# A change to a kernel

A Trainium2 kernel in raw Bass. Each change is traced through the code before it is run; then its result is given, and at the end why.

## The inputs

From the reference program:

~~~python
kernel_name = 'mk_metaformer_d4_conv_nhwc128_r4_2532b5'
~~~

The reference program's inputs, by name, type and shape:

~~~text
x: float32 [1, 128, 128, 32]
L0_conv_ln_in_w: float32 [32]
L0_conv_ln_in_b: float32 [32]
L0_conv_Wga: float32 [32, 32]
L0_conv_bga: float32 [32]
L0_conv_Wla: float32 [32, 32]
L0_conv_bla: float32 [32]
L0_conv_Wgb: float32 [32, 32]
L0_conv_bgb: float32 [32]
L0_conv_Wlb: float32 [32, 32]
L0_conv_blb: float32 [32]
L0_conv_ln_o_w: float32 [32]
L0_conv_ln_o_b: float32 [32]
L0_conv_Wgo: float32 [32, 32]
L0_conv_bgo: float32 [32]
L0_conv_Wlo: float32 [32, 32]
L0_conv_blo: float32 [32]
L0_ffn_gate_w: float32 [16, 32]
L0_ffn_gate_b: float32 [16]
L0_ffn_weight1: float32 [16, 33, 128]
L0_ffn_weight2: float32 [16, 129, 32]
L1_conv_mask: float32 [1, 128, 128]
L1_conv_w_ap: float32 [32, 32]
L1_conv_b_ap: float32 [32]
L1_conv_w_ag: float32 [32, 32]
L1_conv_b_ag: float32 [32]
L1_conv_w_bp: float32 [32, 32]
L1_conv_b_bp: float32 [32]
L1_conv_w_bg: float32 [32, 32]
L1_conv_b_bg: float32 [32]
L1_conv_w_g: float32 [32, 32]
L1_conv_b_g: float32 [32]
L1_conv_w_z: float32 [32, 32]
L1_conv_b_z: float32 [32]
L1_conv_ln_in_w: float32 [32]
L1_conv_ln_in_b: float32 [32]
L1_conv_ln_out_w: float32 [32]
L1_conv_ln_out_b: float32 [32]
L1_ffn_W: float32 [32, 32]
L1_ffn_V: float32 [32, 32]
L1_ffn_gamma: float32 [32]
L1_ffn_beta: float32 [32]
L2_conv_W: float32 [9, 32, 32]
L2_ffn_W: float32 [32, 32]
L2_ffn_V: float32 [32, 32]
L2_ffn_gamma: float32 [32]
L2_ffn_beta: float32 [32]
L3_conv_norm_g: float32 [32]
L3_conv_norm_b: float32 [32]
L3_conv_w1: float32 [32, 64]
L3_conv_b1: float32 [64]
L3_conv_w2: float32 [32, 64]
L3_conv_b2: float32 [64]
L3_conv_wg: float32 [32, 32]
L3_conv_bg: float32 [32]
L3_conv_onorm_g: float32 [32]
L3_conv_onorm_b: float32 [32]
L3_conv_wo: float32 [32, 32]
L3_conv_bo: float32 [32]
L3_ffn_router_w: float32 [32, 8]
L3_ffn_router_b: float32 [8]
L3_ffn_expert_w: float32 [8, 32, 32]
L3_ffn_expert_b: float32 [8, 32]
~~~

## The kernel

This version passes the check below. Parts that the changes do not touch are left out, as marked.

~~~python
from contextlib import ExitStack
import concourse.bass as bass
from concourse import mybir
from concourse.alu_op_type import AluOpType as ALU
F32 = mybir.dt.float32
I32 = mybir.dt.int32
BF16 = mybir.dt.bfloat16
ACT = mybir.ActivationFunctionType
AX = mybir.AxisListType
N = 128
C = 32
G, S = 4, 32
NC = N * C
GC = G * C
BANK = 512
Q = 8
LAG = 2
LOADS = 4
SQ = S // Q
E0, K0, H0 = 16, 8, 128
SEG = N // E0
SEGI = N // SEG
SEGT = SEGI * N
E3 = 8
SLOTS = 4
HALF_ROWS = G * C // 2
TAPS = 9
CHUNK = 16
WARM = 12
ROUNDS = ((CHUNK - WARM, WARM, 0), (0, CHUNK, WARM))
STEPS = WARM + CHUNK
STREAMS = 2
NCH = NC // CHUNK
NS = NCH // STREAMS
NCH_N = N // CHUNK
NS_N = NCH_N // STREAMS
STREAM_ORDER = ((0, 1), (1, 0))
ROWCH = N // CHUNK
ROWS_S = ROWCH // STREAMS
GENERAL_ROUNDS = G * NCH - 1
GENERAL_SCANS = ROWCH - 1
EPS, EPS_C = 1e-5, 1e-6
TRIS = ("L0", "L1", "L3")
POOL_CONSTS = 11
DVE_CONSTS = 12
PAR_FIRST = 16 * 2
PAR_LOADS = 16 * 4
SCAN_COPIES = 36
FAR = 1.0e30
FIXED_TOL = 2.0 ** -22
SCAN_TOL = 2.0 * FIXED_TOL
PAR = {}
# ... lines 53 to 62 left out
NPAR = _at
ROW = {}
# ... lines 65 to 69 left out
NROW = _at
class Stage:
    def __init__(self, name, src, dst, scratch, eps, e2):
        self.name, self.s, self.at = name, {}, {}
        self.src, self.dst, self.scratch = src, dst, scratch
        self.eps, self.e2 = eps, e2
        self.ready = None
        self.function = None
        self.banks_free = []
        self.outputs_of = None
        self.wbank = self.wcol = 0
def build(nc, x_d, par_d, row_d, mask_d, w1_d, w2_d, w2l_d, out_d):
    with ExitStack() as ctx:
        def sb(name, shape, dt=F32):
            return ctx.enter_context(nc.sbuf_tensor(name, shape, dt))
        def sem(name):
            return ctx.enter_context(nc.semaphore(name))
        XR = sb("x_rows", [N, NC])
        XC = sb("x_cols", [N, NC])
        Z = sb("z", [N, NC])
        SQR = sb("squares", [N, NC])
        ZT = sb("z_t", [GC, S, N])
        AB = sb("ab", [N, 2 * NC])
        BT = ZT
        GATE = sb("gate", [N, NC])
        SIG = sb("sig", [N, SLOTS, 2 * GC])
        TMP = sb("tmp", [N, 2, 2 * BANK])
        par = sb("par", [GC, NPAR])
        row = sb("row", [1, NROW])
        mask = sb("mask", [N, N])
        stats = sb("stats", [N, 4, N])
        moments = sb("moments", [N, Q, SQ * G, 3])
        ident = sb("ident", [N, N])
        d32 = sb("d32", [N, C])
        d16 = sb("d16", [N, E0])
# ... lines 105 to 125 left out
        PSUM = ctx.enter_context(nc.psum_tensor("psum", [N, 8 * BANK], F32))
        def bank(b, cols=BANK, n=1):
            return PSUM[:, b * BANK:b * BANK + (n - 1) * BANK + cols]
        def blocks(t):
            return t[:, 0:NC].rearrange("p (g s c) -> p g s c", g=G, s=S)
        def pcol(name, rows=GC):
            a, n = PAR[name]
            return par[0:rows, a:a + n]
        def prow(name):
            a, n = ROW[name]
            return row[0:1, a:a + n]
        ABt = AB[:, :].rearrange("p (a c n) -> p a c n", a=2, c=C)
        x_in = [sem(f"x_in{q}") for q in range(LOADS)]
        par_first = sem("par_first")
        par_in = sem("par_in")
        out_stored = sem("out_stored")
        const_pool = sem("const_pool")
        const_dve = sem("const_dve")
        const_act = sem("const_act")
        X_LOADED = [[(x_in[q * LOADS // Q], 16 * G)] for q in range(Q)]
        families = {
# ... lines 147 to 158 left out
        def stage(name, kinds, own="", src=None, dst=None, scratch=None, eps=0, e2=0.0):
            L = Stage(name, src, dst, scratch, eps, e2)
# ... lines 161 to 173 left out
        def wait_all(eng, levels):
            for s, v in levels:
                eng.wait_ge(s, v)
# ... lines 177 to 180 left out
        r1 = stage("R1", "scale turn rec", "g_ps g_y0 g_y1 g_edge_ps g_edge g_turned", src=XC, eps=1, e2=0.0)
# ... lines 182 to 185 left out
        r2 = stage("R2", "scale turn rec", "g_ps g_y0 g_y1 g_edge_ps g_edge g_turned", src=XC, eps=1, e2=0.0)
# ... lines 187 to 194 left out
        r1.ready = x_chunks(t1)
# ... lines 196 to 198 left out
        r2.ready = [turned(v2)] * Q
        t3.ready = x_chunks(r2)
        f3.ready = x_chunks(t3)
        for L in (t0, t1, t3, f3):
            L.function = ACT.Sigmoid
        f0.function = ACT.Exp
        f0.outputs_of, r1.outputs_of = t0, t1
# ... lines 206 to 208 left out
        def ln_parts():
            return [stats[:, k, :].rearrange("p (q s g) -> p q s g", q=Q, g=G) for k in (0, 3)]
        def ln_moment(q, k):
            return moments[:, q, :, k].rearrange("p (s g) -> p s g", g=G)
        def over_c(t):
            return t.unsqueeze(3).to_broadcast([N, SQ, G, C])
        def by_block(t):
            return t[:, 0:NC].rearrange("p (s g c) -> p s g c", g=G, s=S)
        LN_STEPS = Q + LAG
        def last_channel(L):
            return C - 1 if "one" in L.s else C
        def ln_dve_step(dve, L, u):
            X4 = by_block(L.src) if L is sc else blocks(L.src).rearrange("p g s c -> p s g c")
            Z4 = by_block(Z)
            STD, RSTD = ln_parts()
            q, before = u, u - 1
            if 0 <= q < Q:
                wait_all(dve, L.ready[q])
                for s in range(SQ):
                    for g in range(0, G, 2):
                        k = s * G + g
                        m = dve.bn_stats(moments[:, q, k:k + 2, :].rearrange("p k m -> p (k m)"),
                                         X4[:, SQ * q + s, g:g + 2, :].rearrange("p g c -> p c g"))
                m.then_inc(L.s["moments"], 1)
            if 0 <= before < Q:
                r, c = slice(SQ * before, SQ * u), last_channel(L)
                dve.wait_ge(L.s["std"], L.at["std"] + before + 1)
                dve.reciprocal(RSTD[:, before], STD[:, before]).then_inc(L.s["rstd"], 1)
                if "centred" not in L.s:
                    return
                dve.wait_ge(L.s["moments"], L.at["moments"] + before + 1)
                dve.tensor_tensor(Z4[:, r, :, 0:c], X4[:, r, :, 0:c],
                                  ln_moment(before, 1).unsqueeze(3).to_broadcast([N, SQ, G, c]), ALU.subtract)\
                    .then_inc(L.s["centred"], 1)
        def ln_act_step(act, L, u):
            STD, _ = ln_parts()
            q = u
            if 0 <= q < Q:
                act.wait_ge(L.s["moments"], L.at["moments"] + q + 1)
                act.activation(STD[:, q], ln_moment(q, 2), ACT.Sqrt, bias=eps[:, L.eps:L.eps + 1],
                               scale=(1.0 + L.e2) / C).then_inc(L.s["std"], 1)
                if q == Q - 1 and L.function is not None:
                    warm_table(act, L.function)
            q = u - LAG
            if 0 <= q < Q:
                act.wait_ge(L.s["zt_ps"], L.at["zt_ps"] + q + 1)
                dst = ZT[:, 4 * q:4 * q + 4, :]
                if L is sc:
                    dst = RIN[:, :, 4 * q:4 * q + 4].rearrange("p i n -> p n i")
                if L is r1 or L is r2:
                    dst = ZTIME[:, :, 4 * q:4 * q + 4].rearrange("p n s -> p s n")
                act.activation(dst, bank(q % 2).rearrange("p (s n) -> p s n", s=4), ACT.Copy).then_inc(L.s["zt"], 1)
        def ln_pool_step(pool, L, u):
            q = u - 1
            if 0 <= q < Q:
                Z4, r, c = by_block(Z), slice(SQ * q, SQ * (q + 1)), last_channel(L)
                if "centred" in L.s:
                    pool.wait_ge(L.s["centred"], L.at["centred"] + q + 1)
                    values = Z4
                else:
                    values = blocks(L.src).rearrange("p g s c -> p s g c")
                if "one" in L.s:
                    pool.memset(Z4[:, r, :, c:], 1.0).then_inc(L.s["one"], 1)
                pool.wait_ge(L.s["rstd"], L.at["rstd"] + q + 1)
                _, RSTD = ln_parts()
                pool.tensor_tensor(Z4[:, r, :, 0:c], values[:, r, :, 0:c],
                                   RSTD[:, q].unsqueeze(3).to_broadcast([N, SQ, G, c]), ALU.mult).then_inc(L.s["z"], 1)
        def ln_dve(dve, L):
            for u in range(LN_STEPS):
                ln_dve_step(dve, L, u)
        def ln_act(act, L):
            warm_table(act, ACT.Sqrt)
            act.wait_ge(const_pool, POOL_CONSTS)
            for u in range(LN_STEPS):
                ln_act_step(act, L, u)
        def ln_pool(pool, L):
            for u in range(LN_STEPS):
                ln_pool_step(pool, L, u)
        warmed = [0]
        def warm_table(act, function):
            k = warmed[0]
            warmed[0] += 1
            if k == 0:
                act.wait_ge(const_pool, POOL_CONSTS)
            act.activation(warm_out[:, k:k + 1], onesf[0:1, 0:1], function)
        def turn_pe(pe, L, b, src, ps="zt_ps", act="zt_act", dve="zt_dve"):
            if b >= 2:
                pe.wait_ge(L.s[dve if b % 2 else act], L.at[dve if b % 2 else act] + b // 2)
            for k in range(4):
                m = pe.transpose(bank(b % 2)[:, k * N:(k + 1) * N], src(4 * b + k), ident[:, :])
            m.then_inc(L.s[ps], 1)
        def turn_copy(eng, L, b, dst, done, ps="zt_ps"):
            eng.wait_ge(L.s[ps], L.at[ps] + b + 1)
            if b % 2:
                eng.tensor_copy(dst, bank(b % 2)).then_inc(L.s[done], 1)
            else:
                eng.activation(dst, bank(b % 2), ACT.Copy).then_inc(L.s[done], 1)
        AS_FREED = [6, 7, 2, 3, 4, 5]
        def wait_output_read(pe, L, b):
            T = L.outputs_of
            if T is not None and b % 2 == 0 and b < 6:
                pe.wait_ge(T.s["o_mul"], T.at["o_mul"] + S // 4 - 2 + b // 2)
        def block_of(t):
            return lambda s: t[:, s * GC:(s + 1) * GC]
        def turn_z_pe(pe, L, b):
            pe.wait_ge(L.s["z"], L.at["z"] + b + 1)
            if "one" in L.s:
                pe.wait_ge(L.s["one"], L.at["one"] + b + 1)
            if b >= 2:
                pe.wait_ge(L.s["zt"], L.at["zt"] + b - 1)
            for k in range(4):
                m = pe.transpose(bank(b % 2)[:, k * N:(k + 1) * N], block_of(Z)(4 * b + k), ident[:, :])
            m.then_inc(L.s["zt_ps"], 1)
        def turn_all_z_pe(pe, L):
            for b in range(S // 4):
                turn_z_pe(pe, L, b)
        def consts_pool(pool):
            pool.memset(ident[:, :], 0.0).then_inc(const_pool, 1)
            pool.wait_ge(const_pool, 1)
            pool.affine_select(out=ident[:, :], in_=ident[:, :], compare_op=ALU.not_equal, fill=1.0, base=0,
                               pattern=[[-1, N]], channel_multiplier=1).then_inc(const_pool, 1)
            pool.memset(shift[:, :], 0.0).then_inc(const_pool, 1)
# ... lines 331 to 339 left out
        def consts_dve(dve):
            dve.wait_ge(const_pool, POOL_CONSTS)
            i3 = ident[:, :]
            dve.tensor_reduce(d32[:, :], i3.rearrange("p (g c) -> p c g", g=G), AX.X, ALU.add).then_inc(const_dve, 1)
            dve.tensor_reduce(m4[:, :], i3.rearrange("p (g c) -> p g c", g=G), AX.X, ALU.add).then_inc(const_dve, 1)
            dve.tensor_reduce(d16[:, :], i3.rearrange("p (s e) -> p e s", e=E0), AX.X, ALU.add).then_inc(const_dve, 1)
            dve.tensor_reduce(m8[:, :], i3.rearrange("p (s e) -> p s e", e=E0), AX.X, ALU.add).then_inc(const_dve, 1)
            dve.wait_ge(const_dve, 4)
            g_c = [N, G, C]
            dve.tensor_scalar(cent[:, :].rearrange("p (g c) -> p g c", g=G), m4[:, :].unsqueeze(2).to_broadcast(g_c),
                              -1.0 / C, None, ALU.mult).then_inc(const_dve, 1)
            dve.wait_ge(const_dve, 5)
            dve.tensor_tensor(cent[:, :], cent[:, :], ident[:, :], ALU.add).then_inc(const_dve, 1)
            dve.tensor_scalar(same32[:, :, :], d32[:, :].unsqueeze(1).to_broadcast(g_c), 1.0 / G, None, ALU.mult)\
                .then_inc(const_dve, 1)
# ... lines 355 to 358 left out
            dve.wait_ge(const_dve, 10)
            dve.tensor_tensor(fold[:, :], fold[:, :], ident[:, :], ALU.add).then_inc(const_dve, 1)
            dve.tensor_tensor(m2[:, :], m4[:, 0:2], m4[:, 2:4], ALU.add).then_inc(const_dve, 1)
        def fold_biases(pe, out, w, b, lnb_at=None, w0=None):
            pe.matmul(out, fold[:, :], w, start=True, stop=False)
            if lnb_at is not None:
                pe.matmul(out, lnb_at, w0, start=False, stop=False)
            return pe.matmul(out, last[0:1, :, :], b, start=False, stop=True)
        def by_groups(w, k):
            shape = [GC, k, G, C]
            return w.rearrange("p (k c) -> p k c", k=k).unsqueeze(2).to_broadcast(shape), \
                m4[:, :].unsqueeze(1).unsqueeze(3).to_broadcast(shape)
        TRI_W = 4
        def tri_weights1_dve(dve, L):
            l, sm = L.name, L.s["w_half"]
            dve.tensor_scalar(scaled[l][:, :], pcol(f"{l}_w"), pcol(f"{l}_lnw"), None, ALU.mult).then_inc(sm, 1)
            dve.tensor_scalar(wotmp[l][:, GC:], pcol(f"{l}_wo"), pcol(f"{l}_low"), None, ALU.mult).then_inc(sm, 1)
            dve.tensor_scalar(lnb_at[l][:, :], last[:, :, :].rearrange("p g c -> p (g c)"), pcol(f"{l}_lnb", C), None,
                              ALU.mult).then_inc(sm, 1)
            dve.wait_ge(sm, L.at["w_half"] + 2)
            dve.tensor_tensor(wotmp[l][:, 0:GC].rearrange("p (g c) -> p g c", g=G),
                              wotmp[l][:, GC:].unsqueeze(1).to_broadcast([GC, G, C]),
                              m4[:, :].unsqueeze(2).to_broadcast([GC, G, C]), ALU.mult).then_inc(sm, 1)
        def tri_weights2_dve(dve, L):
            l, sm = L.name, L.s["w_dve"]
            dve.wait_ge(L.s["w_pe"], L.at["w_pe"] + 1)
            dve.wait_ge(const_dve, DVE_CONSTS)
            dve.tensor_tensor(wp[l][:, :, :], bank(L.wbank)[:, 0:5 * C].unsqueeze(1).to_broadcast([GC, 2, 5 * C]),
                              m2[:, :].unsqueeze(2).to_broadcast([GC, 2, 5 * C]), ALU.mult).then_inc(sm, 1)
            dve.tensor_copy(bo[l][:, :], bank(L.wbank)[:, 160:192]).then_inc(sm, 1)
            dve.tensor_copy(wo[l][:, 0, :], bank(L.wbank)[:, 192:320]).then_inc(sm, 1)
            dve.tensor_copy(wo[l][:, 1, :], cent[:, :]).then_inc(sm, 1)
            if L is t0:
                dve.tensor_copy(gate_cent[:, :], bank(L.wbank)[:, 320:320 + E0]).then_inc(f0.s["w_gate"], 1)
        def tri_weights_pe(pe, L):
            l = L.name
            pe.wait_ge(const_dve, DVE_CONSTS)
            pe.wait_ge(L.s["w_half"], L.at["w_half"] + TRI_W)
            pe.matmul(bank(L.wbank)[:, 160:192], pcol(f"{l}_lob", C).to_broadcast([C, N]), pcol(f"{l}_wo", C),
                      start=True, stop=False)
            pe.matmul(bank(L.wbank)[:, 160:192], onesf[:, :], prow(f"{l}_bo"), start=False, stop=True)
            pe.matmul(bank(L.wbank)[:, 192:320], cent[:, :], wotmp[l][:, 0:GC], start=True, stop=True)
            if L is t0:
                pe.matmul(bank(L.wbank)[:, 320:320 + E0], cent[:, :], pcol("gate"), start=True, stop=True)
            fold_biases(pe, bank(L.wbank)[:, 0:5 * C], scaled[l][:, :], prow(f"{l}_b"), lnb_at[l][:, :], pcol(f"{l}_w", C))\
                .then_inc(L.s["w_pe"], 1)
        TRI_LN = 5
        KB = [2, 3, 4, 5]
        def slot_bank(s):
            return 2 * ((s + 1) % SLOTS)
        def slot(s):
            o = slot_bank(s) * BANK
            return PSUM[:, o:o + 2 * BANK].rearrange("p (h f) -> p h f", h=2)[:, :, 0:2 * 5 * C]\
                .rearrange("p h (g w) -> p h g w", g=2)
        def tri_pe(pe, L):
            l = L.name
            def project(s):
                pe.wait_ge(L.s["zt"], L.at["zt"] + (s // 4 + 1 if s < SLOTS - 1 else S // 4))
                if s >= SLOTS:
                    pe.wait_ge(L.s["lin"], L.at["lin"] + s - SLOTS + 1)
                for h in range(2):
                    rows = slice(h * HALF_ROWS, (h + 1) * HALF_ROWS)
                    m = pe.matmul(bank(slot_bank(s) + h, 2 * 5 * C), ZT[rows, s, :], wp[l][rows, :, :],
                                  start=True, stop=True)
                m.then_inc(L.s["proj"], 1)
# ... lines 424 to 450 left out
            def out_project(b):
                pe.wait_ge(L.s["kt"], L.at["kt"] + b + 1)
                if b >= 3:
                    pe.wait_ge(L.s["o_mul"], L.at["o_mul"] + b - 2)
                for k in range(4):
                    for h in range(2):
                        rows = slice(h * HALF_ROWS, (h + 1) * HALF_ROWS)
                        m = pe.matmul(o_bank(b)[:, h, k, :, :], ZT[rows, 4 * b + k, :], wo[l][rows, :, rows],
                                      start=True, stop=True)
                m.then_inc(L.s["o_ps"], 1)
            pe.wait_ge(L.s["k_act"], L.at["k_act"] + 4)
            pe.wait_ge(L.s["k_dve"], L.at["k_dve"] + 4)
            for b in range(S // 4):
                if b >= 2:
                    pe.wait_ge(L.s["kt"], L.at["kt"] + b - 1)
                for k in range(4):
                    m = pe.transpose(bank(b % 2)[:, k * N:(k + 1) * N], block_of(Z)(4 * b + k), ident[:, :])
                m.then_inc(L.s["kt_ps"], 1)
                if b >= 1:
                    out_project(b - 1)
            out_project(S // 4 - 1)
        def o_bank(b):
            o = (2 + 2 * (b % 3)) * BANK
            return PSUM[:, o:o + 2 * BANK].rearrange("p (h s w f) -> p h s w f", h=2, s=4, w=2)
        def k_copy(eng, L, b):
            eng.wait_ge(L.s["k_ps"], L.at["k_ps"] + b + 1)
            out = Z[:, :].rearrange("p (s g c) -> p c g s", g=G, c=C)[:, 4 * b:4 * b + 4]
            src = bank(KB[b % 4]).rearrange("p (c g s) -> p c g s", c=4, g=G)
            if b % 2:
                eng.tensor_copy(out, src).then_inc(L.s["k_dve"], 1)
            else:
                eng.activation(out, src, ACT.Copy).then_inc(L.s["k_act"], 1)
        def tri_act(act, L, after):
            for s in range(S):
                act.wait_ge(L.s["proj"], L.at["proj"] + s + 1)
                act.activation(GATE[:, s * GC:(s + 1) * GC].rearrange("p (h g c) -> p h g c", h=2, g=2),
                               slot(s)[:, :, :, 4 * C:], ACT.Sigmoid).then_inc(L.s["gate"], 1)
                if s >= SLOTS:
                    act.wait_ge(L.s["lin"], L.at["lin"] + s - SLOTS + 1)
                act.activation(SIG[:, s % SLOTS, :].rearrange("p (h g w) -> p h g w", h=2, g=2),
                               slot(s)[:, :, :, 0:2 * C], ACT.Sigmoid).then_inc(L.s["sig"], 1)
            if L is t0:
                for b in range(0, C // 4, 2):
                    turn_copy(act, L, b, BT[:, 4 * b:4 * b + 4, :], "bt_act", "bt_ps")
            warm_table(act, ACT.Sqrt)
            for b in range(0, C // 4, 2):
                k_copy(act, L, b)
            def out_square(b):
                act.wait_ge(L.s["o_ps"], L.at["o_ps"] + b + 1)
                act.activation(SQR[:, b * BANK:(b + 1) * BANK].rearrange("p (s h f) -> p h s f", s=4, h=2),
                               o_bank(b)[:, :, :, 1, :], ACT.Square).then_inc(L.s["o_sq"], 1)
            def out_deviation(b):
                act.wait_ge(L.s["o_sum"], L.at["o_sum"] + b + 1)
                act.activation(stats[:, 0, 16 * b:16 * b + 16], stats[:, 2, 16 * b:16 * b + 16], ACT.Sqrt,
                               bias=eps[:, 1:2], scale=1.0 / C).then_inc(L.s["o_std"], 1)
            for t in range(TRI_LN + LN_STEPS if after else S // 4 + 2):
                if t < S // 4:
                    act.wait_ge(L.s["kt_ps"], L.at["kt_ps"] + t + 1)
                    act.activation(ZT[:, 4 * t:4 * t + 4, :], bank(t % 2), ACT.Copy).then_inc(L.s["kt"], 1)
                if 1 <= t <= S // 4:
                    out_square(t - 1)
                if 2 <= t < S // 4 + 2:
                    out_deviation(t - 2)
                if after:
                    ln_act_step(act, after, t - TRI_LN)
        def to_ab(s):
            return AB[:, :].rearrange("p (w g s) -> p g s w", g=G, s=S)[:, :, s, :]
        def gate_bias(eng, L, b):
            cols = slice(b * BANK, (b + 1) * BANK)
            eng.wait_ge(L.s["gate"], L.at["gate"] + 4 * b + 4)
            eng.tensor_tensor(L.scratch[:, cols].rearrange("p (n c) -> p n c", c=C),
                              GATE[:, cols].rearrange("p (n c) -> p n c", c=C),
                              bo[L.name][:, :].unsqueeze(1).to_broadcast([N, 16, C]), ALU.mult)\
                .then_inc(L.s["xg"], 1)
        def add_x(eng, L, b):
            x = L.scratch[:, b * BANK:(b + 1) * BANK].rearrange("p (s g c) -> p s g c", s=4, g=G)
            eng.wait_ge(L.s["xg"], L.at["xg"] + b + 1)
            eng.tensor_tensor(x, x, blocks(L.src)[:, :, 4 * b:4 * b + 4, :].rearrange("p g s c -> p s g c"), ALU.add)\
                .then_inc(L.s["xb"], 1)
        def masked_product(dve, s):
            for g in range(G):
                w = slice(g * 2 * C, (g + 1) * 2 * C)
                m = dve.scalar_tensor_tensor(out=to_ab(s)[:, g, :], in0=slot(s)[:, g // 2, g % 2, 2 * C:4 * C],
                                             scalar=mask[:, g * S + s:g * S + s + 1], in1=SIG[:, s % SLOTS, w],
                                             op0=ALU.mult, op1=ALU.mult)
            m.then_inc(t1.s["lin"], 1)
        def tri_dve(dve, L, after):
            for s in range(S):
# ... lines 539 to 542 left out
                else:
                    dve.tensor_tensor(to_ab(s).rearrange("p (h g) w -> p h g w", h=2), slot(s)[:, :, :, 2 * C:4 * C], sig,
                                      ALU.mult).then_inc(L.s["lin"], 1)
            if L is t0:
                for b in range(1, C // 4, 2):
                    turn_copy(dve, L, b, BT[:, 4 * b:4 * b + 4, :], "bt_dve", "bt_ps")
# ... lines 549 to 551 left out
            for b in range(1, C // 4, 2):
                k_copy(dve, L, b)
                if L is t0 and b == 1:
                    rec_weights1_dve(dve, r1)
                if L is t0 and b == 3:
                    rec_weights1_dve(dve, r2)
            if L is t0:
                f0_weights_dve(dve)
            def out_sum(b):
                dve.wait_ge(L.s["o_sq"], L.at["o_sq"] + b + 1)
                dve.tensor_reduce(stats[:, 2, 16 * b:16 * b + 16],
                                  SQR[:, b * BANK:(b + 1) * BANK].rearrange("p (n c) -> p n c", c=C), AX.X, ALU.add)\
                    .then_inc(L.s["o_sum"], 1)
            def out_inverse(b):
                dve.wait_ge(L.s["o_std"], L.at["o_std"] + b + 1)
                dve.reciprocal(stats[:, 3, 16 * b:16 * b + 16], stats[:, 0, 16 * b:16 * b + 16]).then_inc(L.s["o_rstd"], 1)
            def out_gate(b):
                dve.wait_ge(L.s["o_rg"], L.at["o_rg"] + b + 1)
                if b >= 2:
                    dve.wait_ge(L.s["done"], L.at["done"] + b - 1)
                dve.tensor_tensor(TMP[:, b % 2, 0:BANK].rearrange("p (s h f) -> p h s f", s=4, h=2),
                                  o_bank(b)[:, :, :, 0, :],
                                  GATE[:, b * BANK:(b + 1) * BANK].rearrange("p (s h f) -> p h s f", s=4, h=2), ALU.mult)\
                    .then_inc(L.s["o_mul"], 1)
            for t in range(TRI_LN + LN_STEPS if after else S // 4 + 4):
# ... lines 577 to 584 left out
        def tri_pool(pool, L, after):
            X4 = blocks(L.src)
            XB = L.scratch
# ... lines 588 to 608 left out
        def turn_x_pe(pe, V):
            src = V.src[:, :].rearrange("p (n c) -> p c n", c=C)
            wait_all(pe, V.ready)
            for b in range(C // 4):
                if b >= 4:
                    pe.wait_ge(V.s["dve" if b % 2 else "act"], V.at["dve" if b % 2 else "act"] + b // 2 - 1)
                for k in range(4):
                    m = pe.transpose(bank(b % 4)[:, k * N:(k + 1) * N], src[:, 4 * b + k, :], ident[:, :])
                m.then_inc(V.s["ps"], 1)
        def turn_x_copy(eng, V, odd):
            dst = V.dst[:, :].rearrange("p (n c) -> p c n", c=C)
            for b in range(odd, C // 4, 2):
                eng.wait_ge(V.s["ps"], V.at["ps"] + b + 1)
                src = bank(b % 4).rearrange("p (c n) -> p c n", c=4)
                if odd:
                    eng.tensor_copy(dst[:, 4 * b:4 * b + 4, :], src).then_inc(V.s["dve"], 1)
                else:
                    eng.activation(dst[:, 4 * b:4 * b + 4, :], src, ACT.Copy).then_inc(V.s["act"], 1)
        LOG = AB[:, 0:SEGT + K0]
        REPL = AB[:, SEGT + K0:2 * (SEGT + K0)]
        PROB = SQR[:, 0:SEGT]
        WGT = SQR[:, SEGT:2 * SEGT]
        WT = GATE[:, 0:SEGI * N].rearrange("p (i f) -> p i f", i=SEGI)
        PM = TMP[:, 0, 0:SEG * C].rearrange("p (s c) -> p s c", s=SEG)
# ... lines 633 to 643 left out
        def f0_weights_dve(dve):
            v = gw[:, :, :].rearrange("p q (b r e) -> p q b r e", b=G, r=2)
            dve.wait_ge(f0.s["w_gate"], f0.at["w_gate"] + 1)
            for q in range(2):
                dve.tensor_tensor(v[:, q, :, q, :], gate_cent[:, :].unsqueeze(1).to_broadcast([GC, G, E0]),
                                  m4[:, :].unsqueeze(2).to_broadcast([GC, G, E0]), ALU.mult).then_inc(f0.s["w_dve"], 1)
        def f0_pe(pe):
            L = f0
# ... lines 652 to 674 left out
            def pool_rows(b):
                name = "wt_dve" if b % 2 else "wt_act"
                pe.wait_ge(L.s[name], L.at[name] + b // 2 + 1)
                for i in range(4 * b, 4 * b + 4):
                    m = pe.matmul(bank(7)[:, 128:128 + SEG * C], WT[:, i, :], zi[:, i], start=(i == 0), stop=(i == SEGI - 1))
                return m
# ... lines 681 to 707 left out
            pe.wait_ge(L.s["plt"], L.at["plt"] + 2)
            pe.matmul(bank(6)[:, 352:352 + C], o2[:, :, :], ident[0:C, 0:C], start=True, stop=True).then_inc(L.s["outm_ps"], 1)
            pe.wait_ge(L.s["outm"], L.at["outm"] + 1)
            for V, count in ((t1, TRI_W), (t3, TRI_W), (f3, 2), (r1, 1), (r2, 1)):
# ... lines 712 to 720 left out
        def f0_act(act):
            L = f0
# ... lines 723 to 738 left out
        def f0_pool(pool):
            pool.memset(LOG[:, SEGT:], -FAR).then_inc(f0.s["pad"], 1)
            pool.wait_ge(f0.s["pad"], 1)
            pool.memset(hid[C:C + 1, 0, :], 1.0).then_inc(f0.s["pad"], 1)
            pool.wait_ge(f0.s["pad"], 2)
        def f0_dve(dve):
            L = f0
            for b in range(4):
                dve.wait_ge(L.s["lg_act"], L.at["lg_act"] + b + 1)
                dve.max(best[:, b * K0:(b + 1) * K0], LOG[:, b * BANK:(b + 1) * BANK]).then_inc(L.s["best"], 1)
            dve.wait_ge(L.s["best"], L.at["best"] + 4)
            dve.max(top[:, 0, :], best[:, :]).then_inc(L.s["top"], 1)
# ... lines 751 to 769 left out
            dve.wait_ge(L.s["mk"], L.at["mk"] + 1)
            dve.tensor_reduce(top[:, 1, :], seg.rearrange("p s k -> p k s"), AX.X, ALU.add).then_inc(L.s["sel"], 1)
            dve.wait_ge(L.s["sel"], L.at["sel"] + 1)
            dve.tensor_tensor(top[:, 2, :], top[:, 1, :], top[:, 0, :], ALU.mult).then_inc(L.s["sel"], 1)
            dve.tensor_scalar(top[:, 3, :], top[:, 1, :], -1.0, FAR, ALU.add, ALU.mult).then_inc(L.s["sel"], 1)
            dve.wait_ge(L.s["sel"], L.at["sel"] + 3)
            dve.tensor_tensor(top[:, 4, :], top[:, 2, :], top[:, 3, :], ALU.add).then_inc(L.s["sel"], 1)
            dve.wait_ge(L.s["sel"], L.at["sel"] + 4)
            dve.match_replace(out=REPL, in_to_replace=top[:, 4, :], in_values=LOG, imm_value=-3.0 * FAR)\
# ... lines 779 to 802 left out
            dve.wait_ge(L.s["pl"], L.at["pl"] + 1)
            dve.tensor_reduce(pool32[:, :], PM.rearrange("p s c -> p c s"), AX.X, ALU.add).then_inc(L.s["pl"], 1)
            dve.wait_ge(L.s["pl"], L.at["pl"] + 2)
            dve.tensor_reduce(small[:, 7:8], pool32[:, :], AX.X, ALU.add).then_inc(L.s["pl"], 1)
            dve.wait_ge(L.s["pl"], L.at["pl"] + 3)
            dve.tensor_scalar(pool32[:, :], pool32[:, :], float(C), small[:, 7:8], ALU.mult, ALU.subtract)\
# ... lines 809 to 812 left out
            dve.tensor_tensor(o2[:, :, :], bank(6)[0:C, 320:320 + E0].unsqueeze(1).to_broadcast([C, SEG, E0]),
                              w2l[:, :].unsqueeze(1).to_broadcast([C, SEG, E0]), ALU.add).then_inc(L.s["plt"], 1)
            dve.wait_ge(L.s["outm_ps"], L.at["outm_ps"] + 1)
            dve.scalar_tensor_tensor(out=outm[:, :, :], in0=bank(6)[:, 352:352 + C].unsqueeze(1).to_broadcast([N, SEG, C]),
# ... lines 817 to 830 left out
        Y = AB[:, 0:(N + 1) * S].rearrange("p (n s) -> p n s", s=S)
# ... lines 832 to 842 left out
        for L in (r1, r2):
            rec_w[L.name] = {k: sb(f"{L.name}_{k}", [GC, GC]) for k in ("wbd", "wraw", "vt")}
            rec_w[L.name] |= {"wbn": wbn, "wbnt": wbnt}
        def rec_weights1_dve(dve, L):
            W, w = rec_w[L.name], pcol(f"{L.name}_W")
            g_c = [GC, G, C]
            groups = m4[:, :].unsqueeze(2).to_broadcast(g_c)
            dve.tensor_reduce(w_cent[:, 0:1], w, AX.X, ALU.add).then_inc(L.s["w_sum"], 1)
            dve.tensor_tensor(W["vt"][:, :].rearrange("p (g c) -> p g c", g=G),
                              pcol(f"{L.name}_VT").unsqueeze(1).to_broadcast(g_c), groups, ALU.mult).then_inc(L.s["w_half"], 1)
# ... lines 853 to 856 left out
                                     in0=w_cent[:, 1:].unsqueeze(1).to_broadcast(g_c), scalar=1.0 / C, in1=groups,
                                     op0=ALU.mult, op1=ALU.mult).then_inc(L.s["w_half"], 1)
        def rec_weights2_dve(dve, L):
            dve.wait_ge(L.s["w_pe"], L.at["w_pe"] + 1)
            dve.tensor_copy(rec_w[L.name]["wraw"][:, :], bank(L.wbank)[:, L.wcol:L.wcol + GC]).then_inc(L.s["w_dve"], 1)
        def rec_weights_pe(pe, L):
            pe.wait_ge(L.s["w_half"], L.at["w_half"] + 2)
            pe.transpose(bank(L.wbank)[:, L.wcol:L.wcol + GC], rec_w[L.name]["wbd"][:, :], ident[:, :])\
                .then_inc(L.s["w_pe"], 1)
        ZTIME = ZT[:, :, :].rearrange("p s f -> p (s f)").rearrange("p (n s) -> p n s", s=S)
        def chunks(t, off, h):
            return t[:, bass.ds(off + h * NS_N * CHUNK, NS_N, CHUNK), :]
        def rec_step(pe, L, off, k, h):
            W, o = rec_w[L.name], bank(2 * h + k, NS)
            return (pe.matmul(o, W["wbnt"][:, :], chunks(ZTIME, off, h), start=True, stop=False),
                    lambda: pe.matmul(o, W["vt"][:, :], chunks(Y, off, h), start=False, stop=True))
        def rec_pe(pe, L):
            W = rec_w[L.name]
            def turn_y(b):
                for s in range(4 * b, 4 * b + 4):
                    m = pe.transpose(bank(4 + b % 4)[:, s % 4 * N:(s % 4 + 1) * N], Y[:, 1:, s], ident[:, :])
                return m
            pe.wait_ge(L.s["w_dve"], L.at["w_dve"] + 1)
            for b in range(-1, 8):
                if b < 7:
                    turn_z_pe(pe, L, b + 1)
                if b < 0:
                    continue
                wait_output_read(pe, L, b)
                pe.wait_ge(L.s["zt"], L.at["zt"] + b + 1)
                if b >= 6:
                    pe.wait_ge(L.s["wx"], L.at["wx"] + b - 5)
                pe.matmul(bank(AS_FREED[b % 6]), W["wraw"][:, :], ZTIME[:, :, 4 * b:4 * b + 4], start=True, stop=True)\
                    .then_inc(L.s["wx_ps"], 1)
            same = same32[:, :, :]
            pe.wait_ge(L.s["bn"], L.at["bn"] + 1)
            pe.matmul(bank(6)[:, 0:1], same, mv[:, 0:1], start=True, stop=True).then_inc(L.s["bn_ps"], 1)
            pe.wait_ge(L.s["bn"], L.at["bn"] + 4)
            pe.matmul(bank(7)[:, 0:1], same, mv[:, 4:5], start=True, stop=True).then_inc(L.s["bn_ps"], 1)
            pe.wait_ge(L.s["bnw"], L.at["bnw"] + 4)
            pe.transpose(bank(6)[:, 0:GC], W["wbn"][:, :], ident[:, :]).then_inc(L.s["bn_ps"], 1)
            pe.wait_ge(L.s["bnw"], L.at["bnw"] + 5)
            for r, (first, steps, before) in enumerate(ROUNDS):
# ... lines 900 to 916 left out
            pe.wait_ge(L.s["chk"], L.at["chk"] + 4)
            pe.transpose(bank(1)[0:1, 0:GC], mv[:, 10:11], ident[:, :]).then_inc(L.s["chk_ps"], 1)
            turn_y(2).then_inc(L.s["y_ps"], 1)
            turn_y(3).then_inc(L.s["y_ps"], 1)
# ... lines 921 to 968 left out
        def rec_pool(pool, L):
            pool.wait_ge(L.s["z"], L.at["z"] + Q)
            for h in range(STREAMS):
                pool.memset(chunks(Y, CHUNK - WARM, h), 0.0).then_inc(L.s[f"step_y{h}"], 1)
        def set_flag(dve, L, differences, bound):
            dve.wait_ge(L.s["chk_ps"], L.at["chk_ps"] + 1)
            dve.tensor_reduce(flag_f[:, :], differences, AX.X, ALU.max).then_inc(L.s["flag"], 1)
            dve.wait_ge(L.s["flag"], L.at["flag"] + 1)
            dve.tensor_scalar(flag_i[:, :], flag_f[:, :], bound, None, ALU.is_gt).then_inc(L.s["flag"], 1)
        def rec_dve(dve, L, after):
            W = rec_w[L.name]
            for b in range(8):
                dve.wait_ge(L.s["wx_ps"], L.at["wx_ps"] + b + 1)
                dve.bn_stats(bns[:, b, :], bank(AS_FREED[b % 6])).then_inc(L.s["wx"], 1)
            dve.wait_ge(L.s["wx"], L.at["wx"] + 8)
            dve.bn_aggr(mv[:, 0:2], bns[:, :, :].rearrange("p b k -> p (b k)")).then_inc(L.s["bn"], 1)
# ... lines 985 to 989 left out
            dve.wait_ge(L.s["bn"], L.at["bn"] + 3)
            dve.tensor_tensor(mv[:, 4:5], mv[:, 3:4], mv[:, 1:2], ALU.add).then_inc(L.s["bn"], 1)
            dve.wait_ge(L.s["bn_ps"], L.at["bn_ps"] + 2)
            dve.tensor_copy(mv[:, 5:6], bank(7, 1)).then_inc(L.s["bnc"], 1)
# ... lines 994 to 1030 left out
            for b in range(1 + LN_STEPS if after else S // 4):
                if b < S // 4:
                    dve.wait_ge(L.s["y_ps"], L.at["y_ps"] + b + 1)
                    x = X4[:, :, 4 * b:4 * b + 4, :].rearrange("p g s c -> p s g c")
                    dve.tensor_tensor(x, x, bank(4 + b % 4).rearrange("p (s g c) -> p s g c", s=4, g=G), ALU.add)\
                        .then_inc(L.s["done"], 1)
                if after:
                    ln_dve_step(dve, after, b - 1)
        NB = N // G
        ROWB = NB + 2
        RIN = GATE[:, :].rearrange("p (i n) -> p i n", i=N)
        SCN = AB[:, 0:(N + 1) * ROWB].rearrange("p (i n) -> p i n", n=ROWB)
        ends = SCN[:, 0:N:CHUNK, 1:1 + NB]
        kept = TMP[:, 0, 0:ROWCH * NB].rearrange("p (k n) -> p k n", n=NB)
        differ = TMP[:, 1, 0:ROWCH * NB]
        toep = sb("toep", [GC, 3, G, C])
        def scan_weights_pool(pool):
            pool.memset(toep[:, :, :, :], 0.0).then_inc(sc.s["w_dve"], 1)
            pool.wait_ge(sc.s["w_dve"], sc.at["w_dve"] + 1)
            pool.wait_ge(par_first, PAR_FIRST)
# ... lines 1051 to 1060 left out
        def scan_rows(t, off, h):
            return t[:, bass.ds(off + h * ROWS_S * CHUNK, ROWS_S, CHUNK), :]
        def scan_pool(pool):
            L = sc
            pool.wait_ge(L.s["z"], L.at["z"] + Q)
            pool.memset(SCN[:, 0, :], 0.0).then_inc(L.s["pads"], 1)
            pool.memset(SCN[:, 1:, 0:ROWB:ROWB - 1], 0.0).then_inc(L.s["pads"], 1)
            pool.wait_ge(L.s["zt"], L.at["zt"] + NB // 4)
            for h in range(STREAMS):
                pool.tensor_copy(scan_rows(SCN[:, :, 1:1 + NB], CHUNK - WARM, h), scan_rows(RIN, CHUNK - WARM - 1, h))\
                    .then_inc(L.s[f"row{h}"], 1)
        def scan_pe(pe):
            L = sc
# ... lines 1074 to 1076 left out
            def turn_rows(b):
                for n in range(4 * b, 4 * b + 4):
                    m = pe.transpose(bank(4 + b % 4)[:, n % 4 * N:(n % 4 + 1) * N], SCN[:, 1:, 1 + n], ident[:, :])
                return m
            def step(off, h):
                for b in range(3):
                    m = pe.matmul(bank(2 + h, ROWS_S * NB), toep[:, b, :, :], scan_rows(SCN[:, :, b:b + NB], off, h),
                                  start=(b == 0), stop=(b == 2))
                return m
# ... lines 1086 to 1100 left out
            pe.wait_ge(L.s["chk"], L.at["chk"] + 2)
            pe.matmul(bank(1)[0:1, 0:GC], mv[:, 10:11], ident[:, :], start=False, stop=True).then_inc(L.s["chk_ps"], 1)
            turn_rows(2).then_inc(L.s["y_ps"], 1)
            turn_rows(3).then_inc(L.s["y_ps"], 1)
# ... lines 1105 to 1123 left out
        def scan_dve(dve):
            L = sc
            dve.wait_ge(L.s["zt"], L.at["zt"] + NB // 4)
            def row_step(off, h):
                return dve.scalar_tensor_tensor(
                    out=scan_rows(SCN[:, :, 1:1 + NB], off + 1, h),
                    in0=bank(2 + h, ROWS_S * NB).rearrange("p (k n) -> p k n", n=NB), scalar=0.0,
                    in1=scan_rows(RIN, off, h), op0=ALU.max, op1=ALU.add)
# ... lines 1132 to 1153 left out
            dve.wait_ge(L.s["chk"], L.at["chk"] + 1)
            dve.tensor_reduce(mv[:, 10:11], differ, AX.X, ALU.max, apply_absolute_value=True).then_inc(L.s["chk"], 1)
            set_flag(dve, L, bank(1)[0:1, 0:GC], 0.0)
            for h in range(STREAMS):
# ... lines 1158 to 1168 left out
            for b in range(NB // 4):
                dve.wait_ge(L.s["y_ps"], L.at["y_ps"] + b + 1)
                x = XR[:, b * BANK:(b + 1) * BANK]
                dve.tensor_tensor(x, x, bank(4 + b % 4), ALU.add).then_inc(L.s["done"], 1)
        wr = sb("wr", [GC, G, E3])
        we = sb("we", [GC, 2, E3 * C])
        rank = sb("rank", [N, E3], BF16)
        NE = N * E3
        RT = [AB[:, k * NE:(k + 1) * NE].rearrange("p (n e) -> p n e", e=E3) for k in range(8)]
# ... lines 1178 to 1181 left out
        EPAIRS = S // 2
        SUM_LAG = 2
        WEIGHED = GATE[:, :].rearrange("p (k f) -> p k f", k=4)
        HALVES = Z[:, :].rearrange("p (j e k f) -> p j e k f", j=4, e=E3 // 2, k=2)
        F3_LOGITS_READ = 6
        LOGITS = bank(6, n=2).rearrange("p (n e) -> p n e", e=E3)
        def f3_out(s):
            if s % 2:
                return PSUM[:, 4 * BANK:6 * BANK].rearrange("p (g e c) -> p e g c", g=G, e=E3)
            return PSUM[:, 0:G * BANK].rearrange("p (g f) -> p g f", g=G)[:, :, 0:E3 * C]\
                .rearrange("p g (e c) -> p e g c", e=E3)
        F3_COLS = E3 + E3 * C
        def f3_weights_pool(pool):
            for e in range(E3):
                pool.memset(rank[:, e:e + 1], float(E3 - e)).then_inc(f3.s["rank"], 1)
        def f3_weights_dve(dve):
            L = f3
            dve.wait_ge(L.s["w_pe"], L.at["w_pe"] + 1)
            src = bank(L.wbank)
            dve.tensor_tensor(wr[:, :, :], src[:, 0:E3].unsqueeze(1).to_broadcast([GC, G, E3]),
                              m4[:, :].unsqueeze(2).to_broadcast([GC, G, E3]), ALU.mult).then_inc(L.s["w_dve"], 1)
            dve.tensor_tensor(we[:, :, :], src[:, E3:F3_COLS].unsqueeze(1).to_broadcast([GC, 2, E3 * C]),
                              m2[:, :].unsqueeze(2).to_broadcast([GC, 2, E3 * C]), ALU.mult).then_inc(L.s["w_dve"], 1)
        def f3_weights_pe(pe):
            a, b = PAR["router"][0], ROW["router_b"][0]
            fold_biases(pe, bank(f3.wbank)[:, 0:F3_COLS], par[:, a:a + F3_COLS], row[0:1, b:b + F3_COLS])\
                .then_inc(f3.s["w_pe"], 1)
        def f3_pe(pe):
            L = f3
            pe.wait_ge(L.s["w_dve"], L.at["w_dve"] + 2)
            def route(b):
                pe.wait_ge(L.s["zt"], L.at["zt"] + b + 1)
                for s in range(4 * b, 4 * b + 4):
                    m = pe.matmul(bank(6 + s // 16)[:, s % 16 * G * E3:(s % 16 + 1) * G * E3], ZT[:, s, :], wr[:, :, :],
                                  start=True, stop=True)
                return m
# ... lines 1218 to 1241 left out
            def add_up(j):
# ... lines 1243 to 1253 left out
                for e in (2, 3):
                    pe.matmul(o[:, 0:GC], ident[:, :], HALVES[:, j % 4, e, 0, :], start=False, stop=False)
                pe.matmul(o, ident[:, :], HALVES[:, j % 4, 1, :, :], start=False, stop=True).then_inc(L.s["e_sum"], 1)
            for j in range(EPAIRS):
                expert(2 * j)
# ... lines 1259 to 1263 left out
        def f3_act(act):
            L = f3
            act.wait_ge(L.s["diff"], L.at["diff"] + 1)
            act.activation(W1S, DIF, ACT.Sigmoid).then_inc(L.s["sg"], 1)
            act.activation(W2S, DIF, ACT.Sigmoid, scale=-1.0).then_inc(L.s["sg"], 1)
        def f3_dve(dve):
            L = f3
            n = [0]
            sm = L.s["top"]
            def then(ins):
                n[0] += 1
                ins.then_inc(sm, 1)
                dve.wait_ge(sm, n[0])
            def per_e(t):
                return t.unsqueeze(2).to_broadcast([N, N, E3])
# ... lines 1279 to 1281 left out
            def choose(logits, m, rm, hot, r, second=False):
                then(dve.tensor_reduce(m, logits, AX.X, ALU.max))
                if second:
                    dve.tensor_tensor(DIF, M1, M2, ALU.subtract).then_inc(L.s["diff"], 1)
                then(dve.tensor_tensor(r, logits, per_e(m), ALU.is_equal))
                then(dve.tensor_tensor(r, r, ranks, ALU.mult))
                then(dve.tensor_reduce(rm, r, AX.X, ALU.max))
                then(dve.tensor_tensor(hot, r, per_e(rm), ALU.is_equal))
# ... lines 1290 to 1297 left out
            def weigh(s):
                dve.wait_ge(L.s["e_ps"], L.at["e_ps"] + s + 1)
                if s >= 4:
                    dve.wait_ge(L.s["e_half"], L.at["e_half"] + s - 3)
                dve.tensor_tensor(WEIGHED[:, s % 4, :].rearrange("p (e g c) -> p e g c", e=E3, g=G), f3_out(s),
                                  wts[:, s].unsqueeze(3).to_broadcast([N, E3, G, C]), ALU.mult).then_inc(L.s["e_mul"], 1)
            def add_pair(j):
                dve.wait_ge(L.s["e_sum"], L.at["e_sum"] + j + 1)
                dve.tensor_tensor(pair_x(j), pair_x(j), bank(6 + j % 2, 2 * GC).rearrange("p (s g c) -> p s g c", s=2, g=G),
                                  ALU.add).then_inc(L.s["done"], 1)
            for j in range(EPAIRS):
                weigh(2 * j)
# ... lines 1310 to 1318 left out
        def pair_x(j):
            return blocks(XC)[:, :, 2 * j:2 * j + 2, :].rearrange("p g s c -> p s g c")
        def half_sum(eng, s, done="e_half"):
            halves = WEIGHED[:, s % 4, :].rearrange("p (a e f) -> p a e f", a=2, f=GC)
            eng.tensor_tensor(HALVES[:, s // 2 % 4, :, s % 2, :], halves[:, 0], halves[:, 1], ALU.add)\
                .then_inc(f3.s[done], 1)
        def quarter_sum(eng, j, done="e_quart"):
            halves = HALVES[:, j % 4, :, 1, :]
            eng.tensor_tensor(halves[:, 0:2], halves[:, 0:2], halves[:, 2:4], ALU.add).then_inc(f3.s[done], 1)
        def f3_pool(pool):
            L = f3
            pool.wait_ge(L.s["sg"], L.at["sg"] + 1)
            pool.tensor_tensor(RT[5], RT[1], W1S.unsqueeze(2).to_broadcast([N, N, E3]), ALU.mult).then_inc(L.s["hot"], 1)
            for s in range(S - 1):
                pool.wait_ge(L.s["e_mul"], L.at["e_mul"] + s + 1)
                if s >= 8:
                    pool.wait_ge(L.s["e_sum"], L.at["e_sum"] + s // 2 - 3)
                half_sum(pool, s)
                if s % 2:
                    pool.wait_ge(L.s["e_half"], L.at["e_half"] + s + 1)
                    quarter_sum(pool, s // 2)
        for L, b, col in ((t0, 2, 0), (t1, 0, 0), (t3, 1, 0), (f3, 4, 0), (r1, 5, 0), (r2, 5, GC)):
            L.wbank, L.wcol = b, col
        def later_weights_pe(pe):
            tri_weights_pe(pe, t3)
            f3_weights_pe(pe)
            rec_weights_pe(pe, r1)
            rec_weights_pe(pe, r2)
        def later_weights_dve(dve):
            tri_weights2_dve(dve, t1)
            tri_weights2_dve(dve, t3)
            f3_weights_dve(dve)
            rec_weights2_dve(dve, r1)
            rec_weights2_dve(dve, r2)
# ... lines 1353 to 1443 left out
def packed(inputs, np):
    def col(a, rows=N):
        a = np.asarray(a).reshape(-1, 1)
        return np.tile(a, (rows // a.shape[0], 1))
    def mat(a):
        return np.tile(np.asarray(a), (G, 1))
# ... lines 1450 to 1464 left out
    rows = [i[L0 + n] for n in ("bga", "bgb", "bla", "blb", "bgo")]
# ... lines 1466 to 1478 left out
def kernel(**inputs):
# ... lines 1480 to 1484 left out
    for name, a in packed(inputs, _np).items():
        a = _np.ascontiguousarray(a)
        arrays[f"in_{name}_dram"] = a
        args.append(nc.dram_tensor(f"in_{name}_dram", a.shape, mybir.dt.from_np(a.dtype), kind="ExternalInput").ap())
    out = nc.dram_tensor("out_0_dram", (N, N, C), F32, kind="ExternalOutput").ap()
# ... lines 1490 to 1493 left out
~~~

## The check

Each version is built for the chip and then run in the instruction-level simulator with its race detector on. The run must end, and the outputs must be finite and agree with the reference within bounds. A version can fail by a data race, a semaphore race, a deadlock, NaN or inf, wrong values, a read of memory that it has not written, or a refusal by the build. The simulator fills memory that was never written with NaN and refuses most reads of bytes that still belong to an earlier tile.

## Change 1, to the kernel above

~~~diff
--- before.py
+++ after.py
@@ -91,6 +91,8 @@
         ZT = sb("z_t", [GC, S, N])
         AB = sb("ab", [N, 2 * NC])
         BT = ZT
+        PROD = SQR
+        SQUARES = AB[:, NC:2 * NC]
         GATE = sb("gate", [N, NC])
         SIG = sb("sig", [N, SLOTS, 2 * GC])
         TMP = sb("tmp", [N, 2, 2 * BANK])
@@ -134,7 +136,7 @@
         def prow(name):
             a, n = ROW[name]
             return row[0:1, a:a + n]
-        ABt = AB[:, :].rearrange("p (a c n) -> p a c n", a=2, c=C)
+        ABt = AB[:, :].rearrange("p (n a c) -> p a c n", a=2, c=C)
         x_in = [sem(f"x_in{q}") for q in range(LOADS)]
         par_first = sem("par_first")
         par_in = sem("par_in")
@@ -255,8 +257,6 @@
                 dst = ZT[:, 4 * q:4 * q + 4, :]
                 if L is sc:
                     dst = RIN[:, :, 4 * q:4 * q + 4].rearrange("p i n -> p n i")
-                if L is r1 or L is r2:
-                    dst = ZTIME[:, :, 4 * q:4 * q + 4].rearrange("p n s -> p s n")
                 act.activation(dst, bank(q % 2).rearrange("p (s n) -> p s n", s=4), ACT.Copy).then_inc(L.s["zt"], 1)
         def ln_pool_step(pool, L, u):
             q = u - 1
@@ -308,6 +308,9 @@
             T = L.outputs_of
             if T is not None and b % 2 == 0 and b < 6:
                 pe.wait_ge(T.s["o_mul"], T.at["o_mul"] + S // 4 - 2 + b // 2)
+        def product_of(t):
+            rows = t[:, :].rearrange("p (f s) -> p s f", s=S)
+            return lambda s: rows[:, s, :]
         def block_of(t):
             return lambda s: t[:, s * GC:(s + 1) * GC]
         def turn_z_pe(pe, L, b):
@@ -464,7 +467,7 @@
                 if b >= 2:
                     pe.wait_ge(L.s["kt"], L.at["kt"] + b - 1)
                 for k in range(4):
-                    m = pe.transpose(bank(b % 2)[:, k * N:(k + 1) * N], block_of(Z)(4 * b + k), ident[:, :])
+                    m = pe.transpose(bank(b % 2)[:, k * N:(k + 1) * N], product_of(PROD)(4 * b + k), ident[:, :])
                 m.then_inc(L.s["kt_ps"], 1)
                 if b >= 1:
                     out_project(b - 1)
@@ -474,8 +477,8 @@
             return PSUM[:, o:o + 2 * BANK].rearrange("p (h s w f) -> p h s w f", h=2, s=4, w=2)
         def k_copy(eng, L, b):
             eng.wait_ge(L.s["k_ps"], L.at["k_ps"] + b + 1)
-            out = Z[:, :].rearrange("p (s g c) -> p c g s", g=G, c=C)[:, 4 * b:4 * b + 4]
-            src = bank(KB[b % 4]).rearrange("p (c g s) -> p c g s", c=4, g=G)
+            out = PROD[:, :].rearrange("p (g c s) -> p g c s", g=G, c=C)[:, :, 4 * b:4 * b + 4, :]
+            src = bank(KB[b % 4]).rearrange("p (c g s) -> p g c s", c=4, g=G)
             if b % 2:
                 eng.tensor_copy(out, src).then_inc(L.s["k_dve"], 1)
             else:
@@ -497,7 +500,7 @@
                 k_copy(act, L, b)
             def out_square(b):
                 act.wait_ge(L.s["o_ps"], L.at["o_ps"] + b + 1)
-                act.activation(SQR[:, b * BANK:(b + 1) * BANK].rearrange("p (s h f) -> p h s f", s=4, h=2),
+                act.activation(SQUARES[:, b * BANK:(b + 1) * BANK].rearrange("p (s h f) -> p h s f", s=4, h=2),
                                o_bank(b)[:, :, :, 1, :], ACT.Square).then_inc(L.s["o_sq"], 1)
             def out_deviation(b):
                 act.wait_ge(L.s["o_sum"], L.at["o_sum"] + b + 1)
@@ -514,7 +517,7 @@
                 if after:
                     ln_act_step(act, after, t - TRI_LN)
         def to_ab(s):
-            return AB[:, :].rearrange("p (w g s) -> p g s w", g=G, s=S)[:, :, s, :]
+            return AB[:, :].rearrange("p (g s w) -> p g s w", g=G, s=S)[:, :, s, :]
         def gate_bias(eng, L, b):
             cols = slice(b * BANK, (b + 1) * BANK)
             eng.wait_ge(L.s["gate"], L.at["gate"] + 4 * b + 4)
@@ -560,7 +563,7 @@
             def out_sum(b):
                 dve.wait_ge(L.s["o_sq"], L.at["o_sq"] + b + 1)
                 dve.tensor_reduce(stats[:, 2, 16 * b:16 * b + 16],
-                                  SQR[:, b * BANK:(b + 1) * BANK].rearrange("p (n c) -> p n c", c=C), AX.X, ALU.add)\
+                                  SQUARES[:, b * BANK:(b + 1) * BANK].rearrange("p (n c) -> p n c", c=C), AX.X, ALU.add)\
                     .then_inc(L.s["o_sum"], 1)
             def out_inverse(b):
                 dve.wait_ge(L.s["o_std"], L.at["o_std"] + b + 1)
@@ -863,7 +866,7 @@
             pe.wait_ge(L.s["w_half"], L.at["w_half"] + 2)
             pe.transpose(bank(L.wbank)[:, L.wcol:L.wcol + GC], rec_w[L.name]["wbd"][:, :], ident[:, :])\
                 .then_inc(L.s["w_pe"], 1)
-        ZTIME = ZT[:, :, :].rearrange("p s f -> p (s f)").rearrange("p (n s) -> p n s", s=S)
+        ZTIME = ZT[:, :, :].rearrange("p s n -> p n s")
         def chunks(t, off, h):
             return t[:, bass.ds(off + h * NS_N * CHUNK, NS_N, CHUNK), :]
         def rec_step(pe, L, off, k, h):
@@ -886,7 +889,7 @@
                 pe.wait_ge(L.s["zt"], L.at["zt"] + b + 1)
                 if b >= 6:
                     pe.wait_ge(L.s["wx"], L.at["wx"] + b - 5)
-                pe.matmul(bank(AS_FREED[b % 6]), W["wraw"][:, :], ZTIME[:, :, 4 * b:4 * b + 4], start=True, stop=True)\
+                pe.matmul(bank(AS_FREED[b % 6]), W["wraw"][:, :], ZT[:, 4 * b:4 * b + 4, :], start=True, stop=True)\
                     .then_inc(L.s["wx_ps"], 1)
             same = same32[:, :, :]
             pe.wait_ge(L.s["bn"], L.at["bn"] + 1)
@@ -1038,7 +1041,7 @@
                     ln_dve_step(dve, after, b - 1)
         NB = N // G
         ROWB = NB + 2
-        RIN = GATE[:, :].rearrange("p (i n) -> p i n", i=N)
+        RIN = GATE[:, :].rearrange("p (n i) -> p i n", i=N)
         SCN = AB[:, 0:(N + 1) * ROWB].rearrange("p (i n) -> p i n", n=ROWB)
         ends = SCN[:, 0:N:CHUNK, 1:1 + NB]
         kept = TMP[:, 0, 0:ROWCH * NB].rearrange("p (k n) -> p k n", n=NB)
~~~

### Trace

1. Hunks in order.
 - New names: `PROD = SQR`, and `SQUARES = AB[:, NC:2*NC]`, columns 4096..8191 of the 8192 in `AB`.
 - `ABt`: from `(a c n)` to `(n a c)`.
 - `ln_act_step`: the special `dst` for r1 and r2 is gone, so the write goes to `ZT[:, 4q:4q+4, :]`.
 - New `product_of`.
 - `tri_pe`: the product transposes read `product_of(PROD)` instead of `block_of(Z)`.
 - `k_copy`: writes `PROD` as `(g c s)` instead of `Z` as `(s g c)`.
 - `out_square` and `out_sum`: `SQUARES` for `SQR`.
 - `to_ab`: from `(w g s)` to `(g s w)`.
 - `ZTIME`: now a permuted view of `[GC, S, N]`; the wx matmul reads `ZT[:, 4b:4b+4, :]`.
 - `RIN`: `(n i)` instead of `(i n)`.
 - No semaphore, wait, bank or allocation changes.

2. Do the writer and reader of `AB` agree? `to_ab(s)` places (g, s, w) at column g*2048 + s*64 + w. `ABt[:, a, c, n]` reads n*64 + a*32 + c. With n = g*32+s and w = a*32+c both give the same column: g=1, s=3, w=40 gives 2048+192+40 = 2280, and n=35, a=1, c=8 gives 2240+32+8 = 2280. The last one, n=127, w=63, is 8191, in bounds. `masked_product` writes 64 contiguous elements for each g, and the other branch splits (h g) with stride 2048; both are plain free-dim steps. The matmuls that read `ABt` sit partly in left-out lines 424 to 450; only their use of the view matters, and the view means the same element.

3. Do `k_copy` and the transposes agree? The bank holds (c g s), c=4; the view "p g c s" has shape [128, 4, 4, 32]. The output slice `[:, :, 4b:4b+4, :]` has the same shape, at g*1024 + c*32 + s. For b=0 columns 0..127 of each g block are written, for b=3 384..511, for b=7 896..1023 (the last c is 31, and 31*32+31 = 1023). Over b=0..7 all 4096 are covered. `product_of(PROD)(s)` reads f*32+s with f = g*32+c, 128 elements in (g c) order, the same order as the old `block_of(Z)`. Both engines that write it, ScalarE and VectorE, read PSUM and write fp32 SBUF, which is legal; TensorE reads SBUF with a step, also legal.

4. Is `PROD` complete when it is read? PE waits for `k_act` + 4 and `k_dve` + 4 before the first transpose. Each engine does four copies per triangle (b even, b odd), each with an increment. Each transpose needs all eight copies, and the wait covers all eight.

5. Does `SQR` hold something live while `PROD` is written? `PROB` and `WGT` belong to f0, between t0 and t1. After t0, their writers run behind the f0 LN, whose transposes PE issues after t0's; the Trainium skill's TensorE page says matmuls start and complete in program order, so the `kt_ps` and `zt_ps` waits cover the `PROD` reads. In the other direction, t1's copies wait on `k_ps`, which rests on t1's whole projection after f0's output. Could `L.scratch` be `SQR`? `gate_bias` fills scratch early and it is held as `XB`, while the passing code overwrote `SQR` block by block in `out_square`, before the gate multiply of that block. A held scratch in `SQR` would have been destroyed there. The stage lines are left out, but this excludes that alias unless `XB` is consumed before the squares; the tail of `tri_pool` is left out.

6. Does `SQUARES` overwrite `AB` while the product still reads it? `out_square(b)` waits `o_ps` + b + 1. That follows `out_project(b)` on PE, after the waits for all eight copies, each of which waited on `k_ps`. So every product matmul over `AB` has completed before the first square is written. The t0 turned copies go to `BT = ZT` and read PSUM; their PE sources also precede `k_ps`. For b=0 the write covers 4096..4607, for b=3 5632..6143, for b=7 7680..8191. `out_sum(b)` waits `o_sq` + b + 1 and reads the same 512. Closed by those two waits.

7. Who touches columns from 4096 of `AB` next?
 - f0: `LOG` is 0..2055, `REPL` 2056..4111, overlapping square block 0 by 16 columns. `match_replace` is on VectorE, which has itself waited on `o_sq` and run `out_sum(0)`, with many waited instructions between. The pool pad covers only 2048..2055.
 - r1: `Y` has 129*32 = 4128 columns, overlapping by 32. Pool's memset rows are 4, 20, ..., 116, all below column 3744. A ScalarE writer of row 128 would come after `out_deviation`, which waited `o_sum`.
 - sc: `SCN` has 4386 columns, and pool writes pads up to the end. It comes after `z` reaches Q, each of which waited on `rstd` from VectorE, later in its queue than any earlier `out_sum`.
 - f3: `RT` covers all of `AB`; the routing chain in `f3_dve` runs on VectorE after `out_inverse` has waited on `o_std`, which ScalarE raises behind `o_sum`, so t3's sums are covered. Pool's `RT[5]` write waits on `sg`, which waits on `diff` from VectorE.
 Each of these overlaps is ordered.

8. `Z` is no longer touched between the first LN and the next stage's LN. The next norm writes `Z` where the product used to be; the earlier readers of `Z`, the LN transposes, finished before `zt`. No reader of the product under the name `Z` is left in the printed lines.

9. `ZTIME`. `ZTIME[:, n, s]` is now `ZT[:, s, n]`. The ScalarE copy writes bank "(s n)" to `ZT[:, 4q:4q+4, :]`, both [128, 4, 128]. The wx matmul b waits `zt` + b + 1 and reads exactly that slab: b=0 rows 0..3, b=3 12..15, b=7 28..31. Its result is now in (s n) order, but the printed consumer is `bn_stats` followed by `bn_aggr`, which is insensitive to order beyond rounding. `rec_step` takes `ds(off + 64h, 4, 16)` rows by 32 s: steps 16 and 128, 128 columns, in the same (k, s) order as `chunks(Y)`. The largest index is 15+64+48 = 127, in bounds.

10. Could r1's `ZT` write hit t1's `out_project` reads? It waits `zt_ps`, which PE raises after all `out_project` matmuls. Closed by TensorE's program-order completion.

11. `RIN`. `RIN[:, i, n]` is at n*128 + i. The write slice for q is columns 512q..512q+511, shape [128, 4, 128], matching the bank. `scan_rows(RIN, ...)` gives [128, 4, 32] for both the pool copy and `row_step`. Both read after `zt` + 8. The remaining scan lines are left out; the printed ones index by name.

12. Weighing. The relayouts agree between writer and reader, and no new access lacks an order. The riskiest new access is the ScalarE write of squares into the upper half of `AB`, closed by `pe.wait_ge(L.s["k_act"], ... + 4)` with its `k_dve` partner ahead of `o_ps`. What is left is an unseen line that assumes the old layout. The forecast is a pass.

Verdict before the run: it passes the check (chance of passing: 90 in 100).

### Result

The version passed the check. It also gave the right result on a Trainium2 chip.

## Why change 1 passed

A near version failed with a data race:

~~~text
RaceCondition: Single-core race (core 0)
WRITE(z) without proper synchronization with prior op READ(z) which is PE instruction #232, but this WRITE is only synchronized with PE instructions through #231.
Prior Instruction I-4412 :  PE Matmult wait:S[tri_kt]>=5 out=[dt.float32@psum_set:[[4096, 128], [1, 128]]] in=[dt.float32@ident_set:[[128, 128], [1, 128]], dt.float32@z_set+24:[[4096, 128], [32, 128]]] start_tensor_calc=True stop_tensor_calc=True is_transpose=True tile_size=(128, 128) tile_position=(0, 0) 
[cut]
~~~

From that version to this one:

~~~diff
--- before.py
+++ after.py
@@ -92,4 +92,6 @@
         AB = sb("ab", [N, 2 * NC])
         BT = ZT
+        PROD = SQR
+        SQUARES = AB[:, NC:2 * NC]
         GATE = sb("gate", [N, NC])
         SIG = sb("sig", [N, SLOTS, 2 * GC])
@@ -466,5 +468,5 @@
                     pe.wait_ge(L.s["kt"], L.at["kt"] + b - 1)
                 for k in range(4):
-                    m = pe.transpose(bank(b % 2)[:, k * N:(k + 1) * N], product_of(Z)(4 * b + k), ident[:, :])
+                    m = pe.transpose(bank(b % 2)[:, k * N:(k + 1) * N], product_of(PROD)(4 * b + k), ident[:, :])
                 m.then_inc(L.s["kt_ps"], 1)
                 if b >= 1:
@@ -476,5 +478,5 @@
         def k_copy(eng, L, b):
             eng.wait_ge(L.s["k_ps"], L.at["k_ps"] + b + 1)
-            out = Z[:, :].rearrange("p (g c s) -> p g c s", g=G, c=C)[:, :, 4 * b:4 * b + 4, :]
+            out = PROD[:, :].rearrange("p (g c s) -> p g c s", g=G, c=C)[:, :, 4 * b:4 * b + 4, :]
             src = bank(KB[b % 4]).rearrange("p (c g s) -> p g c s", c=4, g=G)
             if b % 2:
@@ -499,5 +501,5 @@
             def out_square(b):
                 act.wait_ge(L.s["o_ps"], L.at["o_ps"] + b + 1)
-                act.activation(SQR[:, b * BANK:(b + 1) * BANK].rearrange("p (s h f) -> p h s f", s=4, h=2),
+                act.activation(SQUARES[:, b * BANK:(b + 1) * BANK].rearrange("p (s h f) -> p h s f", s=4, h=2),
                                o_bank(b)[:, :, :, 1, :], ACT.Square).then_inc(L.s["o_sq"], 1)
             def out_deviation(b):
@@ -562,5 +564,5 @@
                 dve.wait_ge(L.s["o_sq"], L.at["o_sq"] + b + 1)
                 dve.tensor_reduce(stats[:, 2, 16 * b:16 * b + 16],
-                                  SQR[:, b * BANK:(b + 1) * BANK].rearrange("p (n c) -> p n c", c=C), AX.X, ALU.add)\
+                                  SQUARES[:, b * BANK:(b + 1) * BANK].rearrange("p (n c) -> p n c", c=C), AX.X, ALU.add)\
                     .then_inc(L.s["o_sum"], 1)
             def out_inverse(b):
~~~

The easiest place to break is the overlap of a triangle's tail with the next layer norm, which `ln_act_step(act, after, t - TRI_LN)` shows. In layout `(g c s)`, `product_of(...)(s)` reads elements s, s+32, ... across all 4096 columns, so every transpose batch up to the last touches the whole buffer. The next norm writes `Z4[:, r, ...]`, 512 columns per q. With the old `block_of(Z)`, batch b read only columns 512b..512b+511, so norm part q met only batch q, transposed long before.

The near version kept the product in `Z`. Its message names a READ of `z_set+24`, step 32, with `tri_kt>=5`: that is 4·6+0 = 24, the first transpose of b=6, whose wait is `kt` + b − 1 = 5. The WRITE(z) was ordered only through the PE instruction before it. The writer is not named; likely it is an early part of the next norm (its multiply).

Here `PROD = SQR` takes those reads out of `Z`. Squares left in `SQR` would likely have met the same whole-buffer reads (not run), and `SQUARES = AB[:, NC:2 * NC]` avoids it. `AB` is free by then: `out_square` waits `o_ps`, behind the `k_act` and `k_dve` waits. The race rule comes from the message, the extents from the code.

The trace in hindsight. The forecast was right. Steps 6 and 8 decided it: the squares in `AB` are ordered behind the product matmuls, and no printed product reader uses `Z` any more. Step 8 closes the `Z` risk thinly: it does not say that the next norm overlaps the transposes, or that a transpose now spans all 4096 columns, which is what the near version failed on. Step 12 ranks the squares above it. Step 5 argued about `L.scratch` without its lines, and steps 2, 7 and 11 rested partly on left-out lines; the pass shows that no conflict the check can see arises there. The chip result was right as well.

To carry over. When a relayout turns a reader's contiguous block into a stride across the whole buffer, check every block-wise writer that overlaps that reader in time, including the next stage's pipelined writes and any scratch output sharing the new buffer.
